# A change to a kernel

A Trainium2 kernel in raw Bass. Each change is traced through the code before it is run; then its result is given, and at the end why.

## The inputs

From the reference program:

~~~python
kernel_name = 'mk_decoder_postln_d1_seqx_r4_9d6765'
~~~

The reference program's inputs, by name, type and shape:

~~~text
x: float32 [16, 256, 256]
ctx_1024: float32 [16, 256, 256]
L0_attn_norm_w: float32 [256]
L0_attn_skip_w: float32 [512, 256]
L0_attn_in_w: float32 [512, 256]
L0_attn_conv_w: float32 [512, 1, 4]
L0_attn_conv_b: float32 [512]
L0_attn_Wd1: float32 [64, 512]
L0_attn_Wd2_w: float32 [512, 64]
L0_attn_Wd2_b: float32 [512]
L0_attn_WB: float32 [16, 512]
L0_attn_WC: float32 [16, 512]
L0_attn_A_log: float32 [512, 16]
L0_attn_W_D: float32 [512]
L0_attn_out_w: float32 [256, 512]
L0_xattn_Wq_w: float32 [256, 256]
L0_xattn_Wq_b: float32 [256]
L0_xattn_Wk_w: float32 [256, 256]
L0_xattn_Wk_b: float32 [256]
L0_xattn_Wv_w: float32 [256, 256]
L0_xattn_Wv_b: float32 [256]
L0_xattn_Wo_w: float32 [256, 256]
L0_xattn_Wo_b: float32 [256]
L0_ffn_gate_w: float32 [15, 256]
L0_ffn_fc1_w: float32 [15, 512, 256]
L0_ffn_fc1_b: float32 [15, 512]
L0_ffn_geglu_mult: float32 [15, 256]
L0_ffn_fc2_w: float32 [15, 256, 256]
L0_ffn_fc2_b: float32 [15, 256]
L0_ffn_s_fc1_w: float32 [1024, 256]
L0_ffn_s_fc1_b: float32 [1024]
L0_ffn_s_geglu_mult: float32 [512]
L0_ffn_s_fc2_w: float32 [256, 512]
L0_ffn_s_fc2_b: float32 [256]
~~~

## The kernel

This version passes the check below. Parts that the changes do not touch are left out, as marked.

~~~python
import numpy as np
import concourse.bass as bass
from concourse import mybir
from contextlib import ExitStack
F32 = mybir.dt.float32
BF16 = mybir.dt.bfloat16
ALU = mybir.AluOpType
ACT = mybir.ActivationFunctionType
AXX = mybir.AxisListType.X
P = 128
B, L, D = 16, 256, 256
T = B * L
TT = L // P
NT = T // P
DC = D // P
EI = 512
EC = EI // P
# ... lines 18 to 25 left out
ITERS = EC * NQ
# ... lines 27 to 34 left out
EPS = 1e-5
NE, TOPK, FE, FS = 15, 3, 256, 512
FEC, FSC = FE // P, FS // P
# ... lines 38 to 42 left out
HC = NH // DC
HG = 4
SCALE = DK ** -0.5
XW = D + 16
# ... lines 47 to 63 left out
def mamba_phase(nc, dram, X, ident, qk):
    with ExitStack() as ctx:
        def sb(name, shape, dt=F32):
            return ctx.enter_context(nc.sbuf_tensor(name, shape, dt))
# ... lines 68 to 73 left out
        w_db = sb("w_db", [P, EC, DD + NBC])
        w_d2 = sb("w_d2", [ZK, EI])
        w_out = sb("w_out", [P, EC, D])
        norm_w = sb("norm_w", [P, DC])
        conv_w = sb("conv_w", [P, EC, TAPS])
        conv_b = sb("conv_b", [P, EC])
        w_D = sb("w_D", [P, EC])
        a_log = sb("a_log", [P, EC, NQ, JB])
        a_neg = sb("a_neg", [P, EC, NQ, JB])
        conv_diag = sb("conv_diag", [P, EC, TAPS, P])
        d_diag = sb("d_diag", [P, EC, P])
# ... lines 85 to 94 left out
        xin = sb("xin", [P, EC, TAPS - 1 + L])
        skip_raw = sb("skip_raw", [P, EC, L])
        zcor = skip_raw
        u = [qk.common[0][:, 0, :, :], sb("u1", [P, EC, L])]
        skip = [qk.common[0][:, 1, :, :], sb("skip1", [P, EC, L])]
        db = sb("db", [ZK, L])
        zabs = sb("zabs", [P, EC, L])
        zexp = sb("zexp", [P, EC, L])
        zln = sb("zln", [P, EC, L])
# ... lines 104 to 110 left out
        inject = sb("inject", [P, RING, JB, L])
        h_pool = sb("h_pool", [P, 2, JB, L])
        hc = sb("hc", [P, HCS, JB, L])
        y_gated = sb("y_gated", [P, EC, L])
# ... lines 115 to 122 stand in the diff
        dup_dram = nc.dram_tensor("dup_rows", (B, 2, 2, P, 2 * L), F32, kind="Internal").ap()
        bc_dram = nc.dram_tensor("bc_rows", (B, MB, 2 * NQ * L), F32, kind="Internal").ap()
        x_first, x_next, x_in, w_first, w_loaded, w_last = (
            sem(n) for n in ("x_first", "x_next", "x_in", "w_first", "w_loaded", "w_last"))
# ... lines 127 to 130 left out
        f_xn, f_tr, f_xnT, f_in, f_xin, f_skip, f_skip_raw, f_conv, f_u = (
            sem("f_" + n) for n in ("xn", "tr", "xnT", "in", "xin", "skip", "skip_raw", "conv", "u"))
# ... lines 133 to 135 left out
        bc_read = [sem(f"bc_read{j}") for j in range(2)]
        delta_dup = [sem(f"delta_dup{j}") for j in range(2)]
        dx_dup = [sem(f"dx_dup{j}") for j in range(2)]
        s_decay, s_inject, s_h, s_hc, s_hc_pool, s_sum, s_sum_pool = (
# ... lines 140 to 147 stand in the diff
            return nq in POOL_HC[c]
        pool_upto = [0]
        for k in range(B * ITERS):
            pool_upto.append(pool_upto[-1] + by_pool(k))
# ... lines 152 to 168 left out
        def as_parts(rows):
            return rows.bitcast(BF16).rearrange("p q (x t) -> p (q x) t", t=L).rearrange("p (c a) t -> p c a t", a=PARTS)
# ... lines 171 to 176 left out
        bo, bo_rest = res[0:PARTS, 0, :], res[0:PARTS, 1, :]
        bo_hi = y_gated[0:PARTS, 0, 0:D // 2].bitcast(BF16)
# ... lines 179 to 183 left out
        def _(sp):
            x_t = dram["x"].rearrange("b (s p) d -> p (b s) d", p=P)
            sp.dma_start(X[:, FIRST, 0:D], x_t[:, FIRST, :]).then_inc(x_first, 16)
# ... lines 187 to 195 left out
            sp.dma_start(X[:, NEXT, 0:D], x_t[:, NEXT, :]).then_inc(x_next, 16)
            sp.wait_ge(w_loaded, 16 * W_LATER)
            for q in range(1, 4):
                part = slice(q * NT // 4, (q + 1) * NT // 4)
                sp.dma_start(X[:, part, 0:D], x_t[:, part, :]).then_inc(x_in, 16)
# ... lines 201 to 237 left out
            def spread_chunk(to, which, c, done):
                for m in range(MB):
                    sp.dma_start(to[m * EB:(m + 1) * EB, :, c, :],
# ... lines 241 to 275 left out
            def stack(to, c, of, order):
                of_v = of[0].rearrange("(h d) (c a t) -> d c h a t", d=DK, c=DC, a=PARTS)
                for i, part in enumerate(order):
                    sp.dma_start(to[i * DK:(i + 1) * DK, c * HC:(c + 1) * HC, :], of_v[:, c, :, part, :]
# ... lines 280 to 284 left out
            sp.wait_ge(out_done, B - 1)
# ... lines 286 to 299 left out
        def _(g):
# ... lines 301 to 340 left out
            def rope(to, value, other, cos, sin, done, n):
                nc.gpsimd.tensor_tensor(to, value, cos, ALU.mult)
                for c in range(DC):
                    last = nc.gpsimd.tensor_tensor(other[:, c, :], value[:, 1 - c, :], sin[:, c, :], ALU.mult)
                link(last)
                nc.gpsimd.tensor_tensor(to, to, other, ALU.add).then_inc(done, n)
# ... lines 347 to 368 left out
        def _(act):
# ... lines 370 to 376 left out
            def root(part, n):
# ... lines 378 to 380 left out
                nc.scalar.activation(nt2[:, part], nt2[:, part], ACT.Exp, scale=-0.5).then_inc(root_made, 1)
            def norm_x(b):
                if b >= 1:
                    act.wait_ge(f_tr, b)
                for s in range(TT):
                    t = b * TT + s
                    last = nc.scalar.activation(xn[:, s, :], X[:, t, 0:D], ACT.Copy, scale=rstd[:, t:t + 1])
                last.then_inc(f_xn, 1)
            def scale_xT(b):
                act.wait_ge(f_tr, b + 1)
                for c in range(DC):
                    last = nc.scalar.activation(xnT[:, c, :], ps_a[:, c, :], ACT.Copy, scale=norm_w[:, c:c + 1])
                last.then_inc(f_xnT, 1)
            def take_xin(b, hf):
                act.wait_ge(f_in, b * 2 + hf + 1)
                nc.scalar.activation(xin[:, hf * 2:hf * 2 + 2, TAPS - 1:], (ps_a if hf else ps_b)[:, :, :],
                                     ACT.Copy).then_inc(f_xin, 1)
            def take_skip(b, hf):
                act.wait_ge(f_skip, b * 2 + hf + 1)
                src = ps_h[0][:, hf * 2:hf * 2 + 2, :] if b == 0 else (ps_a if hf else ps_b)[:, :, :]
                nc.scalar.activation(skip_raw[:, hf * 2:hf * 2 + 2, :], src,
                                     ACT.Copy).then_inc(f_skip_raw, 1)
            def silus(b):
# ... lines 404 to 407 left out
                if b >= 2:
                    act.wait_ge(gated, (b - 1) * EC)
                for n, c in enumerate(CONV_ORDER):
                    if n % 2 == 0:
                        act.wait_ge(f_conv, b * 2 + n // 2 + 1)
                    nc.scalar.activation(u[q][:, c, :], (ps_b if c // 2 else ps_a)[:, c % 2, :], ACT.Silu,
                                         bias=conv_b[:, c:c + 1]).then_inc(f_u, 1)
# ... lines 415 to 417 left out
                nc.scalar.activation(skip[q][:, :, :], skip_raw[:, :, :], ACT.Silu).then_inc(f_u, 1)
# ... lines 419 to 421 left out
            def take_db(b):
# ... lines 423 to 425 left out
                nc.scalar.activation(db[0:DD + NBC, :], ps_a[0:DD + NBC, 0, :], ACT.Copy).then_inc(f_db_sb, 1)
            def softplus_exp(b, hf):
# ... lines 428 to 432 left out
                nc.scalar.activation(zabs[:, at, :], src[:, :, :], ACT.Abs, scale=2.0).then_inc(f_zabs, 1)
                act.wait_ge(f_zabs, n)
                nc.scalar.activation(zexp[:, at, :], zabs[:, at, :], ACT.Exp, scale=-1.0).then_inc(f_zexp, 1)
            def softplus_log(b, hf):
                at, n = slice(hf * 2, hf * 2 + 2), b * 2 + hf + 1
                act.wait_ge(f_zexp, n)
                nc.scalar.activation(zcor[:, at, :], zexp[:, at, :], ACT.Identity, bias=1.0).then_inc(f_zcor, 1)
                act.wait_ge(f_zcor, n * 2 - 1)
                nc.scalar.activation(zln[:, at, :], zcor[:, at, :], ACT.Ln).then_inc(f_zln, 1)
                nc.scalar.activation(zcor[:, at, :], zcor[:, at, :], ACT.Identity, scale=-1.0,
                                     bias=1.0).then_inc(f_zcor, 1)
            def take_delta(b, hf):
                n = b * 2 + hf
                act.wait_ge(f_sp, n + 1)
# ... lines 447 to 463 stand in the diff
                b, i = divmod(k, ITERS)
                c, nq = divmod(i, NQ)
                if k == 0:
                    act.wait_ge(delta_first, 16 * MB)
# ... lines 468 to 474 left out
                for j in range(JB):
                    last = nc.scalar.activation(ps_h[k % 2][:, j, :], delta_n[c // 2][:, j, c % 2, :], ACT.Exp,
                                                scale=a_neg[:, c, nq, j:j + 1])
                last.then_inc(s_decay, 1)
            def take_k(n):
                act.wait_ge(qk.p_k, n + 1)
                for c in range(DC):
                    last = nc.scalar.activation(k_rows[n][:, c, :], ps_h[1][:, n % 2 * DC + c, :], ACT.Identity,
                                                bias=qk.bk[:, c:c + 1])
                last.then_inc(qk.kb_made, 1)
            def take_turned_q(n):
                act.wait_ge(qk.p_tr, n + 1)
                act.wait_ge(f_skip, B * 2)
                nc.scalar.activation(q_turned[n], (ps_a, ps_b)[n][:, :, :], ACT.Copy).then_inc(f_xnT, 1)
            def take_q(n):
# ... lines 490 to 492 left out
                for c in range(DC):
                    last = nc.scalar.activation(q_rows[n][:, c, :], (ps_a, ps_b)[n][:, c, :], ACT.Identity,
                                                bias=qk.bq[:, c:c + 1], scale=SCALE)
# ... lines 496 to 527 left out
            for hf in range(2):
                take_skip(1, hf)
            act.wait_ge(rstd_made, 3)
            for k in range(B * ITERS):
# ... lines 532 to 537 stand in the diff
                    take_db(b + 1)
                if front and i in (5, 7):
                    softplus_exp(b + 1, (i - 5) // 2)
                if front and i == 8:
# ... lines 542 to 549 stand in the diff
                    norm_x(b + 2)
                if entry and i == 11:
                    scale_xT(b + 2)
                if entry and i in (12, 13):
# ... lines 554 to 567 stand in the diff
            def mean_square(part, n):
                chain = Chain(v, init_chain, n * 6, 3)
                v.wait_ge((x_first, x_next, x_in)[n], 16 * 3 if n == 2 else 16)
                for t in range(part.start, part.stop):
                    last = nc.vector.bn_stats(x_stats[:, t, :], X[:, t, 0:D])
# ... lines 573 to 578 left out
                nc.vector.scalar_tensor_tensor(ms[:, part], nt1[:, part], EPS, x_mv[:, part, 1],
                                               ALU.add, ALU.add).then_inc(ms_made, 1)
            def refine(part, n):
                v.wait_ge(root_made, roots_at(n) + 2)
                chain = Chain(v, init_chain, n * 6 + 3, 3)
                chain.link(nc.vector.tensor_tensor(nt1[:, part], nt2[:, part], nt2[:, part], ALU.mult))
                chain.link(nc.vector.tensor_tensor(nt1[:, part], nt1[:, part], ms[:, part], ALU.mult))
                chain.link(nc.vector.tensor_scalar(nt1[:, part], nt1[:, part], -0.5, 1.5, ALU.mult, ALU.add))
                chain.close()
# ... lines 588 to 593 stand in the diff
                for k in range(TAPS):
                    nc.vector.tensor_scalar(conv_diag[:, c, k, :], ident[:, :], conv_w[:, c, k:k + 1], None,
                                            ALU.mult)
                last = nc.vector.tensor_scalar(d_diag[:, c, :], ident[:, :], w_D[:, c:c + 1], None, ALU.mult)
# ... lines 598 to 603 left out
            def split_bo():
                chain = Chain(v, diag_made, A_MADE, BO_STEPS)
                chain.link(nc.vector.tensor_copy(bo_hi, bo))
                chain.link(nc.vector.tensor_scalar(bo_rest, bo_hi, ident[0:PARTS, 0:1], None, ALU.mult))
                for k in range(1, PARTS):
                    chain.link(nc.vector.tensor_tensor(bo, bo, bo_hi, ALU.subtract))
                    chain.link(nc.vector.tensor_copy(bo_hi, bo))
                    chain.link(nc.vector.scalar_tensor_tensor(bo_rest, bo_hi, ident[0:PARTS, k:k + 1], bo_rest,
                                                              ALU.mult, ALU.add))
# ... lines 613 to 618 left out
            def make_dx(b, hf):
# ... lines 620 to 623 left out
                v.wait_ge(f_u, b * (EC + 1) + EC)
                nc.vector.tensor_tensor(dx[:, :, :], (ps_b if hf else ps_a)[:, :, :], u[b % 2][:, at, :],
                                        ALU.mult).then_inc(f_dx, 1)
            def scan(k):
# ... lines 628 to 636 left out
                nc.vector.tensor_tensor_scan(
                    out.rearrange("p j t -> p (j t)"), ps_h[k % 2][:, :, :].rearrange("p j t -> p (j t)"),
                    inject[:, k % RING, :, :].rearrange("p j t -> p (j t)"), 0.0, ALU.mult,
                    ALU.add).then_inc(s_h, 1)
# ... lines 641 to 651 left out
            def gate(b, c):
                k = b * ITERS + c * NQ + NQ - 1
                v.wait_ge(s_sum, hc_count(k))
                v.wait_ge(s_sum_pool, pool_count(k))
                v.wait_ge(f_u, (b + 1) * (EC + 1))
                if b == 0 and c == 0:
# ... lines 658 to 707 stand in the diff
                chain.link(nc.vector.tensor_copy(part[:, :, 0, :], value))
                chain.link(nc.vector.tensor_tensor(value, value, part[:, :, 0, :], ALU.subtract))
                chain.link(nc.vector.tensor_copy(part[:, :, 1, :], value))
# ... lines 711 to 718 stand in the diff
                v.wait_ge(qk.kb_made, n + 1)
                split(k_rows[n], k_parts[n], 18 + 4 * n, qk.k_split)
            make_dx(0, 1)
            v.wait_ge(qk.kr_made, AHEAD)
            v.wait_ge(qk.p_k, AHEAD)
            for k in range(B * ITERS):
                b, i = divmod(k, ITERS)
                scan(k)
                if i % NQ == 2 and (i > 2 or b > 0):
# ... lines 728 to 736 stand in the diff
                    v.wait_ge(qk.got, 16 * K_LOADS)
                    nc.vector.tensor_scalar(qk.bq[:, :], qk.bq[:, :], SCALE, None, ALU.mult
                                            ).then_inc(diag_made, 1)
            gate(B - 1, EC - 1)
            v.wait_ge(qk.q_made, 1)
            v.wait_ge(s_inject, inject_count(B * ITERS - 1))
            v.wait_ge(s_hc, hc_count(B * ITERS - 1))
            for n in range(MADE):
# ... lines 745 to 753 stand in the diff
                pe.wait_ge(f_xn, b + 1)
                if b >= 1:
                    pe.wait_ge(f_delta, (b - 1) * 2 + 1)
                    pe.wait_ge(f_dx, (b - 1) * 2 + 1)
                for c in range(DC):
                    for s in range(TT):
                        last = nc.tensor.transpose(ps_a[:, c, s * P:(s + 1) * P], xn[:, s, c * P:(c + 1) * P],
                                                   ident[:, :])
# ... lines 762 to 789 left out
            def project_db(b):
                pe.wait_ge(f_u, b * (EC + 1) + EC)
                for k in range(EC):
                    last = nc.tensor.matmul(ps_a[0:DD + NBC, 0, :], w_db[:, k, :], u[b % 2][:, k, :],
                                            start=(k == 0), stop=(k == EC - 1))
# ... lines 795 to 802 left out
            def add_softplus(b, hf):
# ... lines 804 to 806 left out
                for w, part, made in ((half_ident, zabs, f_zabs), (ident, zexp, f_zexp), (ident, zln, f_zln)):
# ... lines 808 to 812 left out
                nc.tensor.matmul(dst[:, :, :], ident[:, :], zcor[:, at, :], start=False, stop=True,
                                 skip_group_check=True).then_inc(f_sp, 1)
            def add_input(b, c):
                n = b * EC + c
# ... lines 817 to 823 stand in the diff
            def add_state(b, c, nq, stop):
                k = b * ITERS + c * NQ + nq
                if by_pool(k):
                    n = pool_count(k)
# ... lines 828 to 833 left out
                for j in range(JB):
                    last = nc.tensor.matmul(ps_y[c % 2][j * EB:(j + 1) * EB, 0, :], sel[:, :], part[:, j, :],
                                            start=False, stop=stop)
                last.then_inc(done, 1)
            def sums(b, i):
# ... lines 839 to 845 left out
                if nq == 0:
                    b, c = (b, c - 1) if c else (b - 1, EC - 1)
                    if b >= 0:
                        two = 2 in POOL_HC[c]
                        add_state(b, c, 3, not two)
                        if two:
                            add_state(b, c, 2, True)
            def project_out(b):
# ... lines 854 to 862 stand in the diff
                if n >= 2:
                    pe.wait_ge(qk.kb_made, n - 1)
                for c in range(DC):
                    for k in range(DC):
# ... lines 867 to 869 left out
            def turn_q(n):
                pe.wait_ge(x_made, n + 1)
                pe.wait_ge(f_delta, B * 2)
                pe.wait_ge(f_dx, B * 2)
                for c in range(DC):
                    for s in range(TT):
                        last = nc.tensor.transpose((ps_a, ps_b)[n][:, c, s * P:(s + 1) * P],
                                                   X[:, n * TT + s, c * P:(c + 1) * P], ident[:, :])
# ... lines 878 to 886 left out
            for n in range(20):
                nc.tensor.transpose(ps_h[0][:, 0, 0:P], ident[:, :], ident[:, :])
# ... lines 889 to 896 left out
            for n in range(EC):
# ... lines 898 to 913 left out
            for k in range(B * ITERS):
                b, i = divmod(k, ITERS)
                front, entry, tail = b < B - 1, b < B - 2, b > 0
                if tail and i == 2:
# ... lines 918 to 944 left out
class FfnWeights:
    def __init__(self, nc, ctx):
        def sb(name, shape, dt=F32):
            return ctx.enter_context(nc.sbuf_tensor(name, shape, dt))
# ... lines 949 to 952 left out
        self.factor = sb("s_factor", [P, FSC])
# ... lines 954 to 959 left out
        def sb(name, shape, dt=F32):
            return ctx.enter_context(nc.sbuf_tensor(name, shape, dt))
# ... lines 962 to 967 left out
class SharedExpert:
    def __init__(self, nc, X, ident, ffn, xT, gate, act_T, ps_x, ps_u, ps_g, ps_y, signals):
        self.nc, self.X, self.ident, self.ffn = nc, X, ident, ffn
        self.xT, self.gate, self.act_T = xT, gate, act_T
        self.ps_x, self.ps_u, self.ps_g, self.ps_y = ps_x, ps_u, ps_g, ps_y
        (self.turned, self.xT_made, self.up_done, self.gate_done, self.gelu_made, self.acted,
         self.down_done, self.biased, self.x_made) = signals
    @staticmethod
    def signals(nc, ctx):
        return [ctx.enter_context(nc.semaphore("s_" + n)) for n in (
            "turned", "xT_made", "up_done", "gate_done", "gelu_made", "acted", "down_done", "biased", "x_made")]
    def rows(self, b):
        return self.X[:, b * TT:(b + 1) * TT, 0:D]
    def take_xT(self, act, b):
        act.wait_ge(self.turned, b + 1)
        self.nc.scalar.activation(self.xT[b % 2], self.ps_x[:, :, :], ACT.Copy).then_inc(self.xT_made, 1)
    def gelu(self, act, b):
# ... lines 985 to 987 left out
        for c in range(FSC):
            last = self.nc.scalar.activation(self.gate[:, c, :], self.ps_g[c], ACT.Gelu,
                                             bias=self.ffn.b_up[:, FSC + c:FSC + c + 1])
        last.then_inc(self.gelu_made, 1)
    def add_bias(self, v, b):
        v.wait_ge(self.turned, b + 1)
        self.nc.vector.tensor_tensor(self.rows(b), self.rows(b),
                                     self.ffn.b_down[:, :].unsqueeze(1).to_broadcast([P, TT, D]),
                                     ALU.add).then_inc(self.biased, 1)
    def gated_units(self, v, b):
# ... lines 998 to 1001 left out
        for c in range(FSC):
            last = self.nc.vector.scalar_tensor_tensor(self.act_T[:, c, :], self.ps_u[c],
                                                       self.ffn.b_up[:, c:c + 1], self.gate[:, c, :],
                                                       ALU.add, ALU.mult)
        last.then_inc(self.acted, 1)
    def add_to_x(self, v, b):
        v.wait_ge(self.down_done, b + 1)
        v.wait_ge(self.biased, b + 1)
        self.nc.vector.tensor_tensor(self.rows(b), self.ps_y[:, :, :], self.rows(b), ALU.add).then_inc(self.x_made, 1)
    def transposes(self, pe, b):
        if b >= 1:
            pe.wait_ge(self.xT_made, b)
        for c in range(DC):
            for s in range(TT):
                last = self.nc.tensor.transpose(self.ps_x[:, c, s * P:(s + 1) * P],
                                                self.X[:, b * TT + s, c * P:(c + 1) * P], self.ident[:, :])
# ... lines 1018 to 1033 left out
    def down(self, pe, b):
        pe.wait_ge(self.acted, b + 1)
        if b >= 1:
            pe.wait_ge(self.x_made, b)
        for s in range(TT):
            for k in range(FSC):
                last = self.nc.tensor.matmul(self.ps_y[:, s, :], self.act_T[:, k, s * P:(s + 1) * P],
# ... lines 1041 to 1043 left out
class QKFront:
    LINKS, LOADS = AHEAD + MADE, AHEAD + 9
    def __init__(self, nc, ctx):
        def sb(name, shape, dt=F32):
            return ctx.enter_context(nc.sbuf_tensor(name, shape, dt))
# ... lines 1049 to 1054 left out
        self.whole = sb("common", [P, 3, 2, EC, L])
# ... lines 1056 to 1066 left out
def attention_phase(nc, dram, X, ident, front, ffn, signals, table, slots_dram):
    with ExitStack() as ctx:
        def sb(name, shape, dt=F32):
            return ctx.enter_context(nc.sbuf_tensor(name, shape, dt))
# ... lines 1071 to 1098 left out
        res = sb("a_res", [P, TT, D])
        stats, mv, var = sb("a_stats", [P, TT, 6]), sb("a_mv", [P, TT, 2]), sb("a_var", [P, TT])
        ln_var, r0, r1, r2, r3 = (sb(n, [P, TT]) for n in ("a_ln_var", "a_r0", "a_r1", "a_r2", "a_r3"))
# ... lines 1102 to 1125 left out
        row_step, root_step, x2_made, logits_made = (
            sem("a_" + n) for n in ("row_step", "root_step", "x2_made", "logits_made"))
        ffn_in, down_in = sem("ffn_in"), sem("down_in")
        scaled, late_got = (sem("ffn_" + n) for n in ("scaled", "late_got"))
        route_in, route_step, counted, sent = (sem("r_" + n) for n in ("in", "step", "counted", "sent"))
# ... lines 1131 to 1133 left out
        shared = SharedExpert(nc, X, ident, ffn, [ctxT[j][:, :, :] for j in range(2)], gate, act_T, ps_s[0],
# ... lines 1135 to 1137 left out
        RES, STATS, MEAN, VAR, ROOT, NEWTON, INV, NORM = range(1, 9)
        def row(b, step):
            return b * NORM + step
        TOP, INDEX, CHOICE, HOT, MASK, CODED, CODE, PICKED, ROW, SLOTS = range(1, 11)
        def routed(b, step):
            return b * SLOTS + step
# ... lines 1144 to 1168 left out
        down_loads = ((ffn.factor[:, :], dram["s_mult"]),
# ... lines 1170 to 1173 left out
        def _(sp):
# ... lines 1175 to 1179 left out
            def save_parts(b, made, parts, to, saved):
                sp.wait_ge(made, b + 1)
                sp.dma_start(to[b], parts[:, :, :, :].rearrange("p c a t -> p (c a t)")).then_inc(saved, 16)
            def stack(b, c, to, of, saved, order):
# ... lines 1184 to 1187 left out
                for i, part in enumerate(order):
                    sp.dma_start(to[b % 2][i * DK:(i + 1) * DK, c * HC:(c + 1) * HC, :],
# ... lines 1190 to 1246 left out
        def _(g):
# ... lines 1248 to 1252 left out
            def k_rope(b):
# ... lines 1254 to 1261 left out
                nc.gpsimd.tensor_tensor(krope_a[:, :, :], krope_a[:, :, :], krope_b[:, :, :],
                                        ALU.add).then_inc(kr_made, 1)
            def split(value, parts, done):
                link(nc.gpsimd.tensor_copy(parts[0], value))
                link(nc.gpsimd.tensor_tensor(value, value, parts[0], ALU.subtract))
                link(nc.gpsimd.tensor_copy(parts[1], value))
                link(nc.gpsimd.tensor_tensor(value, value, parts[1], ALU.subtract))
                nc.gpsimd.tensor_copy(parts[2], value).then_inc(done, 1)
# ... lines 1270 to 1279 left out
            def split_max(b, c):
# ... lines 1281 to 1284 left out
                value = neg_max[:, b % 2, :, c * HC:(c + 1) * HC]
                parts = [n_parts[:, :, a, :] for a in range(PARTS)]
                link(nc.gpsimd.tensor_copy(parts[0], value))
                link(nc.gpsimd.tensor_tensor(n_rest[:, :, :], value, parts[0], ALU.subtract))
# ... lines 1289 to 1291 left out
            def scatter(b, j):
                if j == 0:
                    g.wait_ge(route_step, routed(b, SLOTS))
                for t in range(b * TT, (b + 1) * TT):
                    g.indirect_dma_start(
                        out=slots_dram, out_offset=bass.IndirectOffsetOnAxis(ap=slot_of[:, j, t:t + 1], axis=0),
                        in_=X[:, t, :], in_offset=None).then_inc(sent, 16)
# ... lines 1299 to 1328 left out
        def _(act):
# ... lines 1330 to 1336 left out
            def take_q(b):
# ... lines 1338 to 1340 left out
                for c in range(DC):
                    last = nc.scalar.activation(QT[:, c, :], ps_m[1][:, c, :], ACT.Identity,
                                                bias=bq[:, c:c + 1], scale=SCALE)
                last.then_inc(q_made, 1)
            def take_max(b, c):
# ... lines 1346 to 1349 left out
                nc.scalar.activation(nT[:, :], ps_m[1][0:PARTS * HC, 0, :], ACT.Copy).then_inc(n_made, 1)
            def layernorm_root(b):
                act.wait_ge(row_step, row(b, VAR))
                nc.scalar.activation(ln_var[:, :], var[:, :], ACT.Ln).then_inc(root_step, 1)
                act.wait_ge(root_step, b * 2 + 1)
                nc.scalar.activation(r0[:, :], ln_var[:, :], ACT.Exp, scale=-0.5).then_inc(root_step, 1)
            def take_x2T(b):
# ... lines 1357 to 1359 left out
                nc.scalar.activation(x2T[:, :, :], ps_m[0][:, :, :], ACT.Copy).then_inc(x2_made, 1)
            def take_logits(b):
                act.wait_ge(p_l, b + 1)
                nc.scalar.activation(table.logits[:, b * TT:(b + 1) * TT, 0:NE], ps_m[1][:, :, 0:NE],
                                     ACT.Copy).then_inc(logits_made, 1)
            def take_mask(b):
# ... lines 1366 to 1368 left out
                nc.scalar.activation(mask[:, :, :], mask_f[:, :, :], ACT.Copy).then_inc(logits_made, 1)
            def take_k(b):
# ... lines 1371 to 1373 left out
                for c in range(DC):
                    last = nc.scalar.activation(kb[:, c, :], ps_m[0][:, c, :], ACT.Identity, bias=bk[:, c:c + 1])
# ... lines 1376 to 1384 left out
            def scale_rows(rows, factor):
                return nc.scalar.activation(rows, rows, ACT.Copy, scale=factor)
            def scale_shared(c):
                if c == 0:
                    act.wait_ge(down_in, 16 * len(down_loads))
                last = scale_rows(ffn.down[:, c, :], ffn.factor[:, c:c + 1])
# ... lines 1391 to 1399 left out
            for b in range(0, B):
                for h in range(NH):
# ... lines 1402 to 1407 left out
                    if b >= SCALES and pieces and h in (0, 5, 7, 9):
                        step, at = pieces.pop(0)
                        step(*at)
# ... lines 1411 to 1425 left out
                    if real(b - 1) and h == 13:
                        layernorm_root(b - 1)
# ... lines 1428 to 1432 left out
            layernorm_root(B - 1)
# ... lines 1434 to 1451 left out
        def _(v):
            def set_pads():
                nc.vector.tensor_copy(ident_bf[:, :], ident[:, :]).then_inc(pads_set, 1)
                nc.vector.memset(ones_bf[:, :], 1.0).then_inc(pads_set, 1)
                nc.vector.memset(X[:, :, D + NE:XW], 0.0).then_inc(pads_set, 1)
            q_chain = Chain(v, pads_set, PADS, 4)
            def split_q(b, step):
                if step == 0:
# ... lines 1460 to 1462 left out
                if step < PARTS - 1:
                    q_chain.link(nc.vector.tensor_copy(q_parts[:, :, step, :], QT[:, :, :]))
                    q_chain.link(nc.vector.tensor_tensor(QT[:, :, :], QT[:, :, :], q_parts[:, :, step, :], ALU.subtract))
                else:
                    q_chain.close()
                    nc.vector.tensor_copy(q_parts[:, :, step, :], QT[:, :, :]).then_inc(q_split, 1)
# ... lines 1469 to 1483 left out
            def add_rope(b):
                v.wait_ge(roped, b * 2 + 1)
                nc.vector.tensor_tensor(rope_a[:, :, :], rope_a[:, :, :], rope_b[:, :, :], ALU.add).then_inc(roped, 1)
            def take_v(b):
# ... lines 1488 to 1490 left out
                for s in range(TT):
                    last = nc.vector.tensor_tensor(
                        V[b % 2][:, s, :, 0:DK], ps_m[0][:, s, :].rearrange("p (h d) -> p h d", h=NH),
                        bv[:, :].rearrange("p (h d) -> p h d", h=NH), ALU.add)
# ... lines 1495 to 1519 left out
            def residual(b):
                v.wait_ge(p_w, b + 1)
                if b >= 1:
                    v.wait_ge(row_step, row(b - 1, NORM))
                nc.vector.tensor_tensor(res[:, :, :], X[:, b * TT:(b + 1) * TT, 0:D], ps_m[0][:, :, :],
                                        ALU.add).then_inc(row_step, 1)
            def row_stats(b):
                v.wait_ge(row_step, row(b, RES))
                for s in range(TT):
                    last = nc.vector.bn_stats(stats[:, s, :], res[:, s, :])
                last.then_inc(row_step, 1)
            def row_mean(b):
                v.wait_ge(row_step, row(b, STATS))
                for s in range(TT):
                    last = nc.vector.bn_aggr(mv[:, s, :], stats[:, s, :])
                last.then_inc(row_step, 1)
            def row_var(b):
                v.wait_ge(row_step, row(b, MEAN))
                for s in range(TT):
                    last = nc.vector.tensor_scalar(var[:, s:s + 1], mv[:, s, 1:2], EPS, None, ALU.add)
                last.then_inc(row_step, 1)
            def square_root(b):
                v.wait_ge(root_step, b * 2 + 2)
                for s in range(TT):
                    last = nc.vector.tensor_scalar(r1[:, s:s + 1], var[:, s:s + 1], r0[:, s:s + 1], r0[:, s:s + 1],
                                                   ALU.mult, ALU.mult)
                last.then_inc(row_step, 1)
            def newton(b):
                v.wait_ge(row_step, row(b, ROOT))
                for s in range(TT):
                    last = nc.vector.tensor_scalar(r3[:, s:s + 1], r1[:, s:s + 1], -0.5, 1.5, ALU.mult, ALU.add)
                last.then_inc(row_step, 1)
            def row_scale(b):
                v.wait_ge(row_step, row(b, NEWTON))
                for s in range(TT):
                    last = nc.vector.tensor_scalar(r2[:, s:s + 1], r3[:, s:s + 1], r0[:, s:s + 1], None, ALU.mult)
                last.then_inc(row_step, 1)
            def normalize_x(b):
                v.wait_ge(row_step, row(b, INV))
                for s in range(TT):
                    last = nc.vector.tensor_scalar(X[:, b * TT + s, 0:D], res[:, s, :], mv[:, s, 0:1], r2[:, s:s + 1],
# ... lines 1561 to 1578 left out
            def of_expert(values):
# ... lines 1580 to 1586 left out
            def make_mask(b):
# ... lines 1588 to 1590 left out
                nc.vector.tensor_reduce(mask_f[:, :, :], hot[:, :, :, :].rearrange("p s j e -> p s e j"), AXX,
                                        ALU.add).then_inc(route_step, 1)
# ... lines 1593 to 1596 left out
            def finish_code(b):
                v.wait_ge(route_step, routed(b, CODED))
                nc.vector.tensor_reduce(X[:, b * TT:(b + 1) * TT, D:D + NE],
                                        coded[:, :, :, :].rearrange("p s j e -> p s e j"), AXX,
                                        ALU.add).then_inc(route_step, 1)
# ... lines 1602 to 1606 left out
            def sum_slots(b):
                v.wait_ge(route_step, routed(b, PICKED))
                nc.vector.tensor_reduce(slot_f[:, :, :].rearrange("p j s -> p s j"), picked[:, :, :, :], AXX,
                                        ALU.add).then_inc(route_step, 1)
# ... lines 1611 to 1733 left out
            v.wait_ge(row_step, row(B - 1, NORM))
            v.wait_ge(route_step, routed(B - 1, SLOTS))
        @block.tensor
        def _(pe):
# ... lines 1738 to 1814 left out
            def turn_x2(b):
                pe.wait_ge(row_step, row(b, NORM))
# ... lines 1817 to 1842 left out
            for b in range(ROUNDS.start, B):
                for h in range(NH):
# ... lines 1845 to 1890 left out
                    if b >= 0 and real(b + 1) and h == 10:
                        if real(b - 1):
                            pe.wait_ge(row_step, row(b - 1, RES))
# ... lines 1894 to 1904 left out
                    if real(b - 2) and h == 13:
                        if real(b + 1):
                            pe.wait_ge(v_made, b + 2)
                        elif real(b - 1):
                            pe.wait_ge(row_step, row(b - 1, RES))
# ... lines 1910 to 1948 left out
            pe.wait_ge(row_step, row(B - 1, RES))
# ... lines 1950 to 1976 left out
def feed_forward_phase(nc, dram, X, ident, front, ffn, signals, table, weights, lane, slots_dram, y_dram, out):
    with ExitStack() as ctx:
        def sb(name, shape, dt=F32):
            return ctx.enter_context(nc.sbuf_tensor(name, shape, dt))
# ... lines 1981 to 1991 left out
        rows = arena[:, 0:NT * TOPK * D].rearrange("p (t j d) -> p t j d", t=NT, j=TOPK)
# ... lines 1993 to 2012 left out
        rows_of, n_tiles, tile_end, skip, past, jump = (
# ... lines 2014 to 2020 left out
        stats = moments[:, 0:6, :].rearrange("p k t -> p (k t)").rearrange("p (t k) -> p t k", k=6)
        mv = moments[:, 6:8, :].rearrange("p k t -> p (k t)").rearrange("p (t k) -> p t k", k=2)
        var, root, r0, r1, r2, shift = (moments[:, 8 + j, :] for j in range(6))
# ... lines 2024 to 2027 left out
        ps_y = [ps_yy[j][:, 0, :] for j in range(2)]
# ... lines 2029 to 2063 left out
        def _(sp):
# ... lines 2065 to 2072 left out
            def step(i, j):
                t = i * R + j
                sp.wait_ge(e_hid, t + AHEAD + 1)
                sp.wait_ge(e_rows, t + AHEAD + 1)
                load_x(t + R + AHEAD, j + AHEAD)
# ... lines 2078 to 2102 left out
            for a, z in GROUPS:
                sp.wait_ge(normed, z)
                sp.dma_start(o[:, a:z, :], X[:, a:z, 0:D]).then_inc(stored, 16)
# ... lines 2106 to 2132 left out
        def _(act):
            def take_x(t, j):
                act.wait_ge(e_tr, t + 1)
                nc.scalar.activation(xT[j % 2], ps_x[j % 2], ACT.Copy).then_inc(e_xT, 1)
# ... lines 2137 to 2139 left out
            def take_a(t, j):
                act.wait_ge(e_ta, t + 1)
                nc.scalar.activation(aT[j % 2], ps_a[j % 2], ACT.Copy).then_inc(e_aT, 1)
            def step(i, j):
                t = i * R + j
                act.wait_ge(e_h, t + 2)
                take_x(t + 3, j + 3)
                act.wait_ge(e_yp, t + 1)
                take_a(t + 1, j + 1)
                gelu(t + 2, j + 2)
            def take_root(i):
                a, z = GROUPS[i]
                act.wait_ge(var_made, i + 1)
                nc.scalar.activation(root[:, a:z], var[:, a:z], ACT.Sqrt).then_inc(root_made, 1)
            def normalise(i):
                a, z = GROUPS[i]
                act.wait_ge(scale_made, i + 1)
                for t in range(a, z):
                    nc.scalar.activation(X[:, t, 0:D], X[:, t, 0:D], ACT.Identity, scale=r2[:, t:t + 1],
                                         bias=shift[:, t:t + 1]).then_inc(normed, 1)
# ... lines 2160 to 2205 left out
        def _(v):
            chain = Chain(v, chain_s, 0, 14 + 6 * len(GROUPS))
            def make_tables():
# ... lines 2209 to 2223 left out
                nc.vector.tensor_tensor(of_lane[:, 1:2], of_lane[:, 1:2], lane[:, 0:1], ALU.add).then_inc(table_step, 1)
# ... lines 2225 to 2239 left out
            def take_h(t, j):
                e = expert(v, t)
                v.wait_ge(e_h, t + 1)
                nc.vector.tensor_tensor(hid[j % 2].unsqueeze(1), ps_h[j % 2].unsqueeze(1), b1[:, bass.ds(e, 1), :],
                                        ALU.add).then_inc(e_hid, 1)
# ... lines 2245 to 2247 left out
            def take_y(i, j):
# ... lines 2249 to 2253 left out
                nc.vector.tensor_tensor(y[j][:, :, :], ps_y[j % 2].unsqueeze(1), b2[:, bass.ds(e, 1), :],
                                        ALU.add).then_inc(e_y, 1)
            def step(i, j):
                t = i * R + j
                take_h(t + 2, j + 2)
                take_y(i, j)
                multiply(t + 2, j + 2)
            mixed_at, added = {}, set()
            def combine(b):
                v.wait_ge(rows_got[b * TT // PER], 16)
                if b in added:
                    v.wait_ge(shared.x_made, b + 1)
                elif b >= half:
                    v.wait_ge(shared.biased, b + 1)
                elif b >= EARLY:
                    v.wait_ge(shared.x_made, b + 1)
                base = len(mixed_at) * TT * TOPK
                for j in range(TOPK):
                    for s in range(TT):
# ... lines 2273 to 2275 left out
                        nc.vector.scalar_tensor_tensor(
                            X[:, t, 0:D], rows[:, t, j, :], weights[:, t, j:j + 1], X[:, t, 0:D],
                            ALU.mult, ALU.add).then_inc(mixed, 1)
                mixed_at[b] = base + TT * TOPK
            def settle(b):
                v.wait_ge(mixed, mixed_at[b])
                if b >= half:
                    v.wait_ge(shared.x_made, b + 1)
                for s in range(TT):
                    t = b * TT + s
                    nc.vector.bn_stats(stats[:, t, :], X[:, t, 0:D]).then_inc(settled, 1)
            def variance(i):
# ... lines 2288 to 2292 left out
                nc.vector.tensor_scalar(var[:, a:z], mv[:, a:z, 1], EPS, None, ALU.add).then_inc(var_made, 1)
# ... lines 2294 to 2377 left out
        def _(pe):
# ... lines 2379 to 2403 left out
            def step(i, j):
                t = i * R + j
                turn_x(t + 3, i + (j + 3) // R, (j + 3) % R)
                up(t + 2, j + 2)
                turn_a(t + 1, j + 1)
                down(t, j)
# ... lines 2410 to 2453 left out
def load_consts(nc, dram, ident):
    with nc.semaphore("ident_in") as got, nc.Block() as block:
        @block.sync
        def _(sp):
            sp.dma_start(ident[:, :], dram["ident"]).then_inc(got, 16)
            sp.wait_ge(got, 16)
def build(nc, dram, out):
# ... lines 2461 to 2463 left out
    with ExitStack() as ctx:
        def sb(name, shape, dt=F32):
            return ctx.enter_context(nc.sbuf_tensor(name, shape, dt))
        ident = sb("ident", [P, P])
        X = sb("X", [P, NT, XW])
# ... lines 2469 to 2522 left out
    arrays.update(fill=fill, spare_rows=spare)
# ... lines 2524 to 2531 left out
~~~

## The check

Each version is built for the chip and then run in the instruction-level simulator with its race detector on. The run must end, and the outputs must be finite and agree with the reference within bounds. A version can fail by a data race, a semaphore race, a deadlock, NaN or inf, wrong values, a read of memory that it has not written, or a refusal by the build. The simulator fills memory that was never written with NaN and refuses most reads of bytes that still belong to an earlier tile.

## Change 1, to the kernel above

~~~diff
--- before.py
+++ after.py
@@ -115,8 +115,9 @@
         res = sb("res", [P, TT, D])
         stats = sb("stats", [P, TT, 6])
         mv = sb("mv", [P, TT, 2])
-        var, ln_var, r0, r1, r2, shift = (sb(n, [P, TT]) for n in ("var", "ln_var", "r0", "r1", "r2", "shift"))
-        r3 = sb("r3", [P, TT])
+        var, ln_var, r0, vr, vrr, half_off, r2, minus_mean, shift = (
+            sb(n, [P, TT]) for n in ("var", "ln_var", "r0", "vr", "vrr", "half_off", "r2", "minus_mean", "shift"))
+        ln_eps, one_half = sb("ln_eps", [P, 1]), sb("one_half", [P, 1])
         ps_h = [ps(f"ps_h{j}", [P, JB, L]) for j in range(2)]
         ps_y = [ps(f"ps_y{j}", [P, 2, L]) for j in range(2)]
         ps_a, ps_b = ps("ps_a", [P, 2, L]), ps("ps_b", [P, 2, L])
@@ -140,8 +141,11 @@
             sem("s_" + n) for n in ("decay", "inject", "h", "hc", "hc_pool", "sum", "sum_pool"))
         gated, out_done, row_step, root_step, x_made = (
             sem("t_" + n) for n in ("gated", "out", "row_step", "root_step", "x"))
-        RES, STATS, MEAN, VAR, ROOT, NEWTON, INV, SHIFT = range(1, 9)
+        STATS, MEAN = range(1, 3)
+        RES, VAR, LOG, ROOT, VR, VRR, OFF, INV, SHIFT = range(1, 10)
         def row(b, step):
+            return b * MEAN + step
+        def norm(b, step):
             return b * SHIFT + step
         def by_pool(k):
             c, nq = divmod(k % ITERS, NQ)
@@ -447,17 +451,50 @@
                 if n >= 1:
                     act.wait_ge(delta_saved, 16 * n)
                 nc.scalar.activation(delta[:, :, 1:], (ps_b if hf else ps_a)[:, :, 1:], ACT.Copy).then_inc(f_delta, 1)
-            def layernorm_root(b):
-                act.wait_ge(row_step, row(b, VAR))
+            def take_res(b):
+                act.wait_ge(out_done, b + 1)
+                if b >= 1:
+                    act.wait_ge(x_made, b)
+                nc.scalar.activation(res[:, :, :], ps_y[1][:, :, :], ACT.Copy).then_inc(root_step, 1)
+            def row_var(b):
+                act.wait_ge(row_step, row(b, MEAN))
+                nc.scalar.activation(minus_mean[:, :], mv[:, :, 0], ACT.Copy, scale=-1.0)
+                nc.scalar.activation(var[:, :], mv[:, :, 1], ACT.Identity, bias=ln_eps[:, :]).then_inc(root_step, 1)
+            def row_log(b):
+                act.wait_ge(root_step, norm(b, VAR))
                 nc.scalar.activation(ln_var[:, :], var[:, :], ACT.Ln).then_inc(root_step, 1)
-                act.wait_ge(root_step, b * 2 + 1)
+            def row_root(b):
+                act.wait_ge(root_step, norm(b, LOG))
                 nc.scalar.activation(r0[:, :], ln_var[:, :], ACT.Exp, scale=-0.5).then_inc(root_step, 1)
+            def by_rows(b, before, to, value, factor):
+                act.wait_ge(root_step, norm(b, before))
+                for s in range(TT):
+                    last = nc.scalar.activation(to[:, s:s + 1], value[:, s:s + 1], ACT.Copy, scale=factor[:, s:s + 1])
+                last.then_inc(root_step, 1)
+            def row_vr(b):
+                by_rows(b, ROOT, vr, var, r0)
+            def row_vrr(b):
+                by_rows(b, VR, vrr, vr, r0)
+            def row_off(b):
+                act.wait_ge(root_step, norm(b, VRR))
+                nc.scalar.activation(half_off[:, :], vrr[:, :], ACT.Identity, scale=-0.5,
+                                     bias=one_half[:, :]).then_inc(root_step, 1)
+            def row_scale(b):
+                act.wait_ge(root_step, norm(b, OFF))
+                for s in range(TT):
+                    last = nc.scalar.activation(r2[:, s:s + 1], half_off[:, s:s + 1], ACT.Identity,
+                                                scale=r0[:, s:s + 1], bias=r0[:, s:s + 1])
+                last.then_inc(root_step, 1)
+            def row_shift(b):
+                by_rows(b, INV, shift, minus_mean, r2)
             def normalize(b):
-                act.wait_ge(row_step, row(b, SHIFT))
+                act.wait_ge(root_step, norm(b, SHIFT))
                 for s in range(TT):
                     last = nc.scalar.activation(X[:, b * TT + s, 0:D], res[:, s, :], ACT.Identity,
                                                 scale=r2[:, s:s + 1], bias=shift[:, s:s + 1])
                 last.then_inc(x_made, 1)
+            rows = {4: take_res, 7: row_var, 8: row_log, 9: row_root, 10: row_vr, 11: row_vrr, 12: row_off,
+                    13: row_scale, 14: row_shift, 15: normalize}
             def make_decay(k):
                 if k >= B * ITERS:
                     return
@@ -532,6 +569,8 @@
                 b, i = divmod(k, ITERS)
                 front, entry, tail = b < B - 1, b < B - 2, b > 0
                 make_decay(k + 2)
+                if tail and i in rows:
+                    rows[i](b - 1)
                 if front and i == 2:
                     silus(b + 1)
                 if front and i == 4:
@@ -542,8 +581,6 @@
                     take_delta(b + 1, 0)
                 if front and i in (6, 8):
                     softplus_log(b + 1, (i - 6) // 2)
-                if tail and i == 7:
-                    layernorm_root(b - 1)
                 if front and i == 10:
                     take_delta(b + 1, 1)
                 if entry and i == 9:
@@ -554,14 +591,12 @@
                     take_xin(b + 2, i - 12)
                 if entry and i in (14, 15):
                     take_skip(b + 2, i - 14)
-                if tail and i == 13:
-                    normalize(b - 1)
                 if b == B - 1 and i in (9, 10):
                     take_turned_q(i - 9)
             for n in range(MADE):
                 take_q(n)
-            layernorm_root(B - 1)
-            normalize(B - 1)
+            for step in rows.values():
+                step(B - 1)
             act.wait_ge(x_made, B)
         @block.vector
         def _(v):
@@ -588,6 +623,8 @@
                 nc.vector.tensor_tensor(rstd[:, part], nt1[:, part], nt2[:, part], ALU.mult).then_inc(rstd_made, 1)
             mean_square(FIRST, 0)
             refine(FIRST, 0)
+            nc.vector.memset(ln_eps[:, :], EPS / 4.0)
+            nc.vector.memset(one_half[:, :], 0.5)
             nc.vector.tensor_scalar(half_ident[:, :], ident[:, :], 0.5, None, ALU.mult)
             v.wait_ge(w_first, 16 * W_FIRST)
             for c in range(EC):
@@ -658,50 +695,19 @@
                     v.wait_ge(qk.k_saved, 16 * AHEAD)
                 if b >= 1:
                     v.wait_ge(out_done, b)
-                nc.vector.tensor_tensor(y_gated[:, c, :], ps_y[c % 2][:, 0, :], skip[b % 2][:, c, :],
-                                        ALU.mult).then_inc(gated, 1)
-            def residual(b):
-                v.wait_ge(out_done, b + 1)
-                if b >= 1:
-                    v.wait_ge(x_made, b)
-                nc.vector.scalar_tensor_tensor(res[:, :, :], X[:, b * TT:(b + 1) * TT, 0:D], 2.0, ps_y[1][:, :, :],
-                                               ALU.mult, ALU.add).then_inc(row_step, 1)
+                nc.vector.scalar_tensor_tensor(y_gated[:, c, :], ps_y[c % 2][:, 0, :], 0.5, skip[b % 2][:, c, :],
+                                               ALU.mult, ALU.mult).then_inc(gated, 1)
             def row_stats(b):
-                v.wait_ge(row_step, row(b, RES))
+                v.wait_ge(root_step, norm(b, RES))
                 for s in range(TT):
                     last = nc.vector.bn_stats(stats[:, s, :], res[:, s, :])
                 last.then_inc(row_step, 1)
             def row_mean(b):
                 v.wait_ge(row_step, row(b, STATS))
+                if b >= 1:
+                    v.wait_ge(root_step, norm(b - 1, VAR))
                 for s in range(TT):
                     last = nc.vector.bn_aggr(mv[:, s, :], stats[:, s, :])
-                last.then_inc(row_step, 1)
-            def row_var(b):
-                v.wait_ge(row_step, row(b, MEAN))
-                for s in range(TT):
-                    last = nc.vector.tensor_scalar(var[:, s:s + 1], mv[:, s, 1:2], EPS, None, ALU.add)
-                last.then_inc(row_step, 1)
-            def square_root(b):
-                v.wait_ge(root_step, b * 2 + 2)
-                for s in range(TT):
-                    last = nc.vector.tensor_scalar(r1[:, s:s + 1], var[:, s:s + 1], r0[:, s:s + 1], r0[:, s:s + 1],
-                                                   ALU.mult, ALU.mult)
-                last.then_inc(row_step, 1)
-            def newton(b):
-                v.wait_ge(row_step, row(b, ROOT))
-                for s in range(TT):
-                    last = nc.vector.tensor_scalar(r3[:, s:s + 1], r1[:, s:s + 1], -0.5, 1.5, ALU.mult, ALU.add)
-                last.then_inc(row_step, 1)
-            def row_scale(b):
-                v.wait_ge(row_step, row(b, NEWTON))
-                for s in range(TT):
-                    last = nc.vector.tensor_scalar(r2[:, s:s + 1], r3[:, s:s + 1], r0[:, s:s + 1], None, ALU.mult)
-                last.then_inc(row_step, 1)
-            def row_shift(b):
-                v.wait_ge(row_step, row(b, INV))
-                for s in range(TT):
-                    last = nc.vector.tensor_scalar(shift[:, s:s + 1], mv[:, s, 0:1], r2[:, s:s + 1], -1.0,
-                                                   ALU.mult, ALU.mult)
                 last.then_inc(row_step, 1)
             def split(value, part, base, done):
                 chain = Chain(v, init_chain, base, 4)
@@ -711,8 +717,6 @@
                 chain.link(nc.vector.tensor_tensor(value, value, part[:, :, 1, :], ALU.subtract))
                 chain.close()
                 nc.vector.tensor_copy(part[:, :, 2, :], value).then_inc(done, 1)
-            rows = {4: (residual, row_stats), 5: (row_mean,), 6: (row_var,), 10: (square_root,), 11: (newton,),
-                    12: (row_scale,), 13: (row_shift,)}
             make_dx(0, 0)
             refine(REST, 2)
             for n in range(AHEAD):
@@ -728,9 +732,10 @@
                     gate(b if i > 2 else b - 1, i // NQ - 1 if i > 2 else EC - 1)
                 if not by_pool(k):
                     weigh(k)
-                if b > 0:
-                    for step in rows.get(i, ()):
-                        step(b - 1)
+                if b > 0 and i == 5:
+                    row_stats(b - 1)
+                if b > 0 and i == 6:
+                    row_mean(b - 1)
                 if b < B - 1 and i in (9, 11):
                     make_dx(b + 1, (i - 9) // 2)
                 if b == 0 and i == 15:
@@ -745,9 +750,8 @@
                 if n:
                     v.wait_ge(qk.q_made, n + 1)
                 split(q_rows[n], q_parts[n], 18 + 4 * (AHEAD + n), qk.q_split)
-            for steps in rows.values():
-                for step in steps:
-                    step(B - 1)
+            row_stats(B - 1)
+            row_mean(B - 1)
         @block.tensor
         def _(pe):
             def transposes(b):
@@ -817,7 +821,7 @@
                 if n >= 2:
                     pe.wait_ge(gated, n - 1)
                 if c == 1 and b >= 1:
-                    pe.wait_ge(row_step, row(b - 1, RES))
+                    pe.wait_ge(root_step, norm(b - 1, RES))
                 for j in range(JB):
                     nc.tensor.matmul(ps_y[c % 2][j * EB:(j + 1) * EB, 0, :], d_diag[:, c, j * EB:(j + 1) * EB],
                                      u[b % 2][:, c, :], start=True, stop=False)
@@ -854,9 +858,10 @@
                 pe.wait_ge(w_last, 16)
                 pe.wait_ge(gated, (b + 1) * EC)
                 for s in range(TT):
+                    nc.tensor.matmul(ps_y[1][:, s, :], ident[:, :], X[:, b * TT + s, 0:D], start=True, stop=False)
                     for k in range(EC):
                         last = nc.tensor.matmul(ps_y[1][:, s, :], y_gated[:, k, s * P:(s + 1) * P], w_out[:, k, :],
-                                                start=(k == 0), stop=(k == EC - 1))
+                                                start=False, stop=(k == EC - 1))
                 last.then_inc(out_done, 1)
             def project_k(n):
                 pe.wait_ge(qk.kr_made, n + 1)
~~~

### Trace

1. The hunks, in order.
- Allocation: `r1`, `r3` go; `vr`, `vrr`, `half_off`, `minus_mean` [P, TT] and `ln_eps`, `one_half` [P, 1] are new.
- Counters: `row(b, step) = 2b + step` on `row_step`; `norm(b, step) = 9b + step` on `root_step`.
- ScalarE: `take_res` (PSUM `ps_y[1]` to `res`), the variance, log, root, Newton and shift steps, `normalize`; `rows` maps i = 4, 7..15.
- ScalarE loop: `rows[i](b - 1)` added; the old calls at i = 7 and 13 removed; the tail runs all steps for B-1.
- VectorE setup: two memsets with no increment.
- VectorE: `gate` gains a factor 0.5; `residual` and five small steps removed; `row_stats` waits on `root_step`; `row_mean` gains a wait.
- VectorE loop: `row_stats` at i = 5, `row_mean` at i = 6, both again in the tail.
- TensorE: `add_input` waits on `root_step`; `project_out` opens each s with an identity matmul of `X`, `start=True`.

2. Counts on `root_step`. One sequence increments in `take_res`, `row_var`, `row_log`, `row_root`, `row_vr`, `row_vrr`, `row_off`, `row_scale`, `row_shift`: nine, equal to SHIFT = 9. Sequence 0 runs 1..9, sequence 7 runs 64..72, sequence 15 runs 136..144. Only ScalarE increments it. `row_step` gets two per sequence from VectorE only: 1, 2 for b = 0, 31, 32 for b = 15. The attention phase uses its own `"a_"` semaphores. Counts and constants agree.

3. Arithmetic. Old: res = 2X + y·W, eps = EPS. New: res = X + (0.5y)·W, half of the old value, with variance a quarter and `EPS / 4.0`. The normalised result is the same. Newton: r2 = (0.5 − 0.5·var·r0²)·r0 + r0 = r0(1.5 − 0.5·var·r0²), as before. shift = −mean·r2. The printed loop of `project_out` adds no bias.

4. PSUM flags in `project_out`. `ps_y[1]` is [P, 2, 256] fp32, 2048 bytes, one bank if allocated on a bank boundary. The Trainium skill, "PSUM — Partial Sum Buffer", states that a first matmul clears the written-bits of the whole bank but not the data. s = 0: identity matmul overwrites columns 0..255, four matmuls add. s = 1: `start=True` clears the bits after group 0 has ended; its data stays. Groups run one after the other, so both sums survive.

5. The new TensorE read of `X[:, b*TT+s, 0:D]`. Was it loaded, and is it overwritten in time? The `X` loads reach ScalarE through `rstd_made` and `norm_x(b)`, then TensorE through `pe.wait_ge(f_xn, b + 1)`. The overwrite is `normalize(b)`, which waits `norm(b, SHIFT)`, a chain starting at `take_res(b)` with `act.wait_ge(out_done, b + 1)`; `out_done` is incremented on the last matmul, and matmuls complete in program order. Both directions are ordered.

6. The bank `ps_y[1]`, now read by ScalarE. Before the read: `out_done >= b+1`, and `project_out` itself waited `gated >= (b+1)*EC`, so VectorE's `gate(b, 3)` read is finished. After the read: `add_input(b+1, 1)` waits `norm(b, RES)`. Later writers and VectorE readers follow from that matmul. `ps_y[0]` is a separate tensor.

7. `res`, `stats`, `mv`. `take_res(b)` waits `x_made >= b`, so `normalize(b-1)` has completed, and that chain lies behind `row_stats(b-1)` through `row_var`'s wait on `row(b-1, MEAN)`. `row_stats(b)` waits `norm(b, RES)`, which also lies behind `row_mean(b-1)`, so `stats` is free. `row_mean(b)` waits `norm(b-1, VAR)`. Does that cover the `minus_mean` activation, which reads `mv[:, :, 0]` and carries no increment? The increment sits on the next ScalarE instruction; the PSUM page gives the ScalarE queue as strict FIFO, and `by_rows`, `norm_x` and `make_decay` all signal on the last of a group. `row_shift` reads `minus_mean` after `norm(b, INV)`, five increments further on. The reuse of `var`, `r0`, `r2`, `shift`, `minus_mean` in the next sequence lies behind `x_made >= b` and the per-step waits.

8. `ln_eps` and `one_half`. Written by VectorE memsets with no increment, first read at `row_var(0)` and `row_off(0)` on ScalarE. `row_var(0)` waits `row_step >= 2`, incremented by a `bn_aggr` far later in the same VectorE stream, after many self-waits such as `v.wait_ge(row_step, row(b, STATS))`. The `half_ident` write beside them likewise has no increment of its own. The later increment orders the memsets.

9. Operands. `ACT.Copy` with a [P, 1] scale matches `norm_x`; `ACT.Identity` with scale and bias pointers matches `normalize`; `mv[:, :, 0]` is a strided fp32 read along the partition. `gate` takes one PSUM tensor input, one SBUF input and an immediate, within the one-PSUM-input rule. `Copy` is never given a bias.

10. Deadlock at i = 4. ScalarE in trip (b, 4) blocks in `take_res(b-1)` on `out_done >= b`, having issued decays up to k+2 (i = 6) and `silus(b+1)` at i = 2. `project_out(b-1)` needs `gated >= b*EC`, from `gate(b-1, 3)` at VectorE's i = 2, needing scans to i = 2 only. The TensorE schedule in lines 918 to 944 is left out. The printed `if tail and i == 2:` opens it, and the old VectorE `residual` blocked on the same count at its i = 4, before `scan` 5, so `project_out` comes early. `take_db(b+1)` at i = 4 now follows `take_res`; TensorE work needing it (softplus sums for ScalarE's i = 5) would have to stand ahead of `project_out`, and no printed line places it there.

11. Deadlock at i = 5..7. VectorE at i = 5 waits `norm(b-1, RES)`, issued by ScalarE at i = 4. ScalarE at i = 7 waits `row(b-1, MEAN)`, issued at VectorE's i = 6, which needs decays 5 and 6 (issued by ScalarE's i = 4), `gate(b, 0)` and the TensorE sums. ScalarE has by then issued everything through i = 6 and decay 9. The old `layernorm_root` waited at the same i = 7 on a VectorE step of i = 6, after `softplus_exp(b+1, 1)`; the new wait comes before it. TensorE's `add_softplus(b+1, 1)` serves `take_delta` at i = 10, later than the sums VectorE needs at i = 6. Steps 8..15 wait only on ScalarE itself.

12. `x_made` now comes at i = 15 instead of 13. `turn_q(n)` waits `x_made >= n+1` for n = 0, 1, met long before b = 15. In the tail, ScalarE runs `take_q`, then `take_res(15)`; VectorE runs the q splits, then `row_stats(15)`, `row_mean(15)`. ScalarE's `row_var(15)` waits `row_step >= 32`, and VectorE's waits (`q_made`, 136, 128) are all issued earlier. The wait `sp.wait_ge(out_done, B - 1)` is followed by omitted lines.

13. Weighing. No fault follows from the printed lines. The riskiest new access is ScalarE's read of `ps_y[1]` in `take_res`, closed by `act.wait_ge(out_done, b + 1)` ahead and `pe.wait_ge(root_step, norm(b - 1, RES))` behind. Remaining risk lies in the unsignalled `minus_mean` write and the unseen TensorE order. The forecast is a pass.

Verdict before the run: it passes the check (chance of passing: 72 in 100).

### Result

The version passed the check. It also gave the right result on a Trainium2 chip.

## Why change 1 passed

A near version failed with a data race:

~~~text
PsumBankConflict: PSUM bank conflict (core 0): Activation READ(ps_y1) and the earlier DVE READ(ps_y1) both use PSUM bank 5, partitions 0-31, and nothing orders them: the earlier instruction is DVE instruction #171 and engine Activation is only synchronized with DVE instructions through #169.
Prior Instruction I-4303 : DVE BNStats out=[dt.float32@stats_set+6:[[12, 128], [1, 6]]] in=[dt.float32@ps_y1_set+256:[[512, 128], [1, 256]]]  update:S[t_row_step]++1
Current Instruction I-1612 : ACT Activation wait:S[t_out]>=1 out=[dt.float32@res_set:[[512, 128], [1, 512]]] in=[dt.float32@ps_y1_set:[[512, 128], [1, 512]], 0, 1, 0] func=ActivationFunctionType.Copy  update:S[t_root_step]++1
~~~

From that version to this one:

~~~diff
--- before.py
+++ after.py
@@ -699,7 +699,7 @@
                                                ALU.mult, ALU.mult).then_inc(gated, 1)
             def row_stats(b):
-                v.wait_ge(out_done, b + 1)
+                v.wait_ge(root_step, norm(b, RES))
                 for s in range(TT):
-                    last = nc.vector.bn_stats(stats[:, s, :], ps_y[1][:, s, :])
+                    last = nc.vector.bn_stats(stats[:, s, :], res[:, s, :])
                 last.then_inc(row_step, 1)
             def row_mean(b):
@@ -733,7 +733,7 @@
                 if not by_pool(k):
                     weigh(k)
-                if b > 0 and i == 4:
+                if b > 0 and i == 5:
                     row_stats(b - 1)
-                if b > 0 and i == 5:
+                if b > 0 and i == 6:
                     row_mean(b - 1)
                 if b < B - 1 and i in (9, 11):
@@ -822,5 +822,4 @@
                     pe.wait_ge(gated, n - 1)
                 if c == 1 and b >= 1:
-                    pe.wait_ge(row_step, row(b - 1, STATS))
                     pe.wait_ge(root_step, norm(b - 1, RES))
                 for j in range(JB):
~~~

The most fragile place is `ps_y[1]`, 2 × 256 fp32 = 2048 bytes per partition, which the message places in PSUM bank 5. The Trainium skill, "PSUM — Partial Sum Buffer", states the rule: two engines on one bank and quadrant at once collide, reads against reads included, and may return wrong data.

In the near version `row_stats` waited only `v.wait_ge(out_done, b + 1)` and ran `bn_stats` on `ps_y[1][:, s, :]`. `take_res` waited on the same count. For b = 0 both engines were released by `out_done >= 1`, with nothing between them. The message names that pair: I-4303, the BNStats at offset 256 (s = 1) that increments `t_row_step`, and I-1612, the Copy into `res` with `wait:S[t_out]>=1`.

In the passing version `bn_stats` reads `res[:, s, :]` in SBUF after `v.wait_ge(root_step, norm(b, RES))`, so ScalarE is the only reader of the projected sum. VectorE's earlier `gate` reads lie behind `pe.wait_ge(gated, (b + 1) * EC)` and `out_done`. The next write, `add_input` with c = 1, waits `norm(b - 1, RES)`, which now suffices because no VectorE read remains to be waited for. The chip run gave the right result; no chip run of the near version is shown.

The trace in hindsight. Step 6 decided it: `out_done`, `gated` and `norm(b, RES)` fence ScalarE's read of the bank; step 7 placed `row_stats` behind `norm(b, RES)`. The read-against-read rule was applied but not stated.

Step 7 miscounts: `norm(b, INV)` is six increments after `norm(b, VAR)` (VAR = 2, INV = 8), not five; the ordering it argues is unaffected.

Steps 10 and 11 rested on the left-out TensorE schedule, and step 12 on the unseen end of the sync stream. The result settles these: no deadlock, and values within bounds. It also settles step 4's condition as far as values go, and the unsignalled `minus_mean` and memset writes of steps 7 and 8 raised no race.

To carry over. When a PSUM evacuation moves from VectorE to ScalarE, list every remaining reader of that bank and quadrant: two engines released by the same producer count collide even if both only read. Check that each other consumer reads the SBUF copy or is ordered before or after the first reader, by a wait on its increment or through another engine, as `gate` is here.
